# A change to a kernel

A Trainium2 kernel in raw Bass. Each change is traced through the code before it is run; then its result is given, and at the end why.

## The inputs

The reference program's inputs, by name, type and shape:

~~~text
x: float32 [16, 56, 128]
ctx_1024: float32 [16, 1500, 128]
fside_SxS2_0: float32 [56, 1500]
L0_attn_Wq: float32 [128, 128]
L0_attn_Wk: float32 [128, 128]
L0_attn_Wv: float32 [128, 128]
L0_attn_Wo: float32 [128, 128]
L0_xattn_W_q: float32 [128, 1024]
L0_xattn_W_k: float32 [128, 1024]
L0_xattn_W_v: float32 [128, 1024]
L0_xattn_W_out: float32 [1024, 128]
L0_xattn_b_out: float32 [128]
L0_ffn_gate_w: float32 [128, 8]
L0_ffn_w1: float32 [8, 128, 512]
L0_ffn_w2: float32 [8, 512, 128]
L1_attn_wq_c: float32 [128]
L1_attn_wq_b: float32 [128]
L1_attn_wk_c: float32 [128]
L1_attn_wk_b: float32 [128]
L1_attn_wv_c: float32 [128]
L1_attn_wv_b: float32 [128]
L1_attn_wo_c: float32 [128]
L1_attn_wo_b: float32 [128]
L1_xattn_W_q: float32 [128, 128]
L1_xattn_b_q: float32 [128]
L1_xattn_W_k: float32 [128, 128]
L1_xattn_b_k: float32 [128]
L1_xattn_W_v: float32 [128, 128]
L1_xattn_b_v: float32 [128]
L1_xattn_W_o: float32 [128, 128]
L1_xattn_b_o: float32 [128]
L1_ffn_Wg: float32 [128, 8]
L1_ffn_bg: float32 [8]
L1_ffn_Wt: float32 [128, 1]
L1_ffn_bt: float32 [1]
L1_ffn_W1: float32 [8, 128, 512]
L1_ffn_b1: float32 [8, 512]
L1_ffn_W2: float32 [8, 512, 128]
L1_ffn_b2: float32 [8, 128]
~~~

## The kernel

This version passes the check below. Parts that the changes do not touch are left out, as marked.

~~~python
import math
import numpy as np
import concourse.bass as bass
from concourse import mybir
from contextlib import ExitStack
B, S, D = 16, 56, 128
NTOK = B * S
HALF = NTOK // 2
QTOK = NTOK // 4
HB = B // 2
NH = 16
HQ = NH * S
NT = HQ // 128
HD = D // NH
XD = 64
S2 = 1500
KC = 125
NC = S2 // KC
KB = 500
NKB = S2 // KB
E = 8
FF = 512
NF = FF // 128
CAP = 2 * S // E
EPS = 1e-5
THRESHOLD = 0.125
PAIRS = B // 2
SIZES = (4, 3)
GA, TILES, UNITS = 4, 7, 21
QUAD = 4 * HD
WCOLS = E + 1
HL_COLS = 12 * S2 + 3 * HQ
KROWS = 3 * QUAD + 2
LATE_P = 5
LAG = 4
SCOLS = 256
# ... lines 37 to 42 stand in the diff
def decoder_kernel(nc, t, out):
    fp32, fp32r = mybir.dt.float32, mybir.dt.float32r
    ALU, ACT, AX = mybir.AluOpType, mybir.ActivationFunctionType, mybir.AxisListType.X
    ctx = ExitStack()
    with ctx:
        def sb(name, shape, dt=fp32):
            return ctx.enter_context(nc.sbuf_tensor(name, shape, dt))
        def sem(name):
            return ctx.enter_context(nc.semaphore(name))
        ident = sb("ident", [128, 128])
        ones = sb("ones", [128, 128])
# ... lines 54 to 68 left out
        gate_w = [sb(f"gate_w{l}", [128, WCOLS]) for l in range(2)]
        gate_b = sb("gate_b", [S, WCOLS])
        b1 = sb("b1", [128, 2, E * NF])
        b2 = sb("b2", [E, D])
        X_area = sb("X_area", [128, NTOK + LENT])
        X = X_area[:, 0:NTOK]
        QO_area = sb("QO_area", [128, B * HQ + LENT])
        QO = QO_area[:, LENT:LENT + B * HQ].rearrange("p (b q) -> p b q", b=B)
# ... lines 77 to 82 left out
        prob = [sb("prob_a", [128, 4, S2]), sb("prob_b", [128, 3, S2])]
# ... lines 84 to 88 left out
        inv_area = sb("inv_area", [128, 3 * 512])
        inv_cols = [inv_area[:, 0:512], inv_area[:, 512:512 + 384]]
        HL = sb("HL", [128, HL_COLS], fp32r)
        hl_taken = [0]
        def halved(rows, cols):
            at = hl_taken[0]
            hl_taken[0] += cols
            assert hl_taken[0] <= HL_COLS, hl_taken
            return HL[0:rows, at:at + cols]
# ... lines 98 to 100 left out
        w1 = [ctxT[:, i * FF:(i + 1) * FF] for i in range(2)]
        w2 = [ctxV[:, i * NF:(i + 1) * NF, :] for i in range(2)]
        hl_taken = [0]
        xn_hl = [halved(128, NTOK) for i in range(2)]
        w1_hl = [[halved(128, FF) for h in range(2)] for i in range(2)]
# ... lines 106 to 111 stand in the diff
            at = taken[0]
            taken[0] += cols
            assert taken[0] <= B * HQ
            return QO_flat[0:rows, at:at + cols]
# ... lines 116 to 127 left out
        gate = carve(S, B * WCOLS).rearrange("p (b e) -> p b e", b=B)
        gate2 = carve(S, B * E).rearrange("p (b e) -> p b e", b=B)
        routed = carve(S, B * E)
        gate_stat = carve(S, 4 * B).rearrange("p (k b) -> p k b", k=4)
        gT = carve(128, S)
# ... lines 133 to 138 stand in the diff
        taken = [0]
        late_out = carve(128, B * 4 * S)
        late_qHL = carve(3 * QUAD, 4 * NTOK).bitcast(fp32r).rearrange("p (j t) -> p j t", j=4)
# ... lines 142 to 156 left out
        XC, SQ, XN = (prob1[:, i * NTOK:(i + 1) * NTOK] for i in range(3))
        XN_pad = prob1[:, 2 * NTOK:3 * NTOK + 8]
        ln_scale = SQ[:, 0:QTOK]
        qk_fold = prob0[:, S2 + HQ:S2 + HQ + NH * 128].rearrange("p (h c) -> p h c", h=NH)
# ... lines 161 to 166 stand in the diff
        vo_kept = nc.dram_tensor("vo_kept", (128, NH * 128), fp32).ap()
# ... lines 168 to 170 left out
        PS = ctx.enter_context(nc.psum_tensor("PS", [128, 8, 512], fp32))
        PSF = PS[:, :, :].rearrange("p a b -> p (a b)")
        def two(bank):
            return PS[:, bank:bank + 2, 0:HALF]
        def half_of(x, h):
            return x[:, h * HALF:(h + 1) * HALF]
        def halves(x):
            return x.rearrange("p (a b) -> p a b", a=2)
        ld_x, ld_const, ld_sa, ld_sa1, ld_fold, ld_xa, ld_ffn, ld_bias = (
            sem(n) for n in ("ld_x", "ld_const", "ld_sa", "ld_sa1", "ld_fold", "ld_xa", "ld_ffn", "ld_bias"))
        out_done = sem("out_done")
        consts_set = sem("consts_set")
        x_ready = sem("x_ready")
        ln_mean, ln_centred, ln_squared, ln_var, ln_std, ln_inv, ln_spread, xn_ready = (
            sem(n) for n in ("ln_mean", "ln_centred", "ln_squared", "ln_var", "ln_std", "ln_inv", "ln_spread",
                             "xn_ready"))
        dve_step = sem("dve_step")
        pool_step = sem("pool_step")
        pool_count = [0]
        names = ("q v qkv vcopy kset vset scores sub exp tr trc pv norm out").split()
        sa = [{n: sem(f"sa{l}_{n}") for n in names} for l in range(2)]
        fold_mm, fold_ev, vo_out = sem("fold_mm"), sem("fold_ev"), sem("vo_out")
        names = ("q qp qpa qpd kspl vspl scores biased mx exp tr trh trc pv inv norm out").split()
        xa0 = {n: sem(f"xa0_{n}") for n in names}
        inv_out, ld_inv = ([sem(f"{n}{g}") for g in range(2)] for n in ("inv_out", "ld_inv"))
        ld_k = [sem("ld_k0")]
        ld_late = [sem(f"ld_late{i}") for i in range(2)]
        names = ("wqrep qp qhi qlo qset ones kmm khi klo stack vmm vev mxmm mx nmsplit nmtr nmcopy nmrow "
                 "sc exp pv padd sum norm wo out").split()
# ... lines 200 to 208 stand in the diff
            def link(self, eng, ins):
                ins.then_inc(dve_step, 1)
                self.count = self.count + 1
                eng.wait_ge(dve_step, self.count)
        def hold_clock(count):
            for i in range(count):
                nc.tensor.matmul(PS[:, 7, 0:HALF], mean_w[:, :], half_of(X, i % 2), start=True, stop=True)
        def norm_tensor(pe, n, between=None):
# ... lines 217 to 219 left out
            else:
                pe.wait_ge(x_ready, n)
# ... lines 222 to 260 left out
        def wait_past(eng, signal, b, back):
            if not isinstance(b, int) or b >= back:
                eng.wait_ge(signal, b - (back - 1))
# ... lines 264 to 583 left out
            def halve(hi, lo, x, last):
                nc.gpsimd.tensor_tensor(hi, x, once(x), ALU.mult).then_inc(pool_step, 1)
                pool_count[0] += 1
                pool.wait_ge(pool_step, pool_count[0])
                nc.gpsimd.tensor_tensor(lo, x, hi.bitcast(fp32), ALU.subtract).then_inc(last, 1)
# ... lines 589 to 699 left out
        def cross_vector(dve, chain):
# ... lines 701 to 744 left out
            def scale_out(b, g):
# ... lines 746 to 751 left out
                if g == 0:
# ... lines 753 to 755 left out
                    ins = nc.vector.tensor_tensor(slot[:, :, 3, SU:S], at[:, :, 4 * SU:128], inv[:, :, 4 * SU:128],
                                                  ALU.mult)
                else:
                    ins = nc.vector.tensor_tensor(
# ... lines 760 to 762 left out
                ins.then_inc(m["norm"], 1)
# ... lines 764 to 779 left out
            for b in range(B):
                phase(b, 1)
# ... lines 782 to 787 stand in the diff
            x = X[:, HALF - S:2 * HALF - S]
            nc.vector.scalar_tensor_tensor(x, PS[:, 1, 0:HALF], bias, x, ALU.add, ALU.add)
# ... lines 790 to 793 left out
            nc.vector.scalar_tensor_tensor(x, PS[:, 0, 0:S], bias, x, ALU.add, ALU.add).then_inc(x_ready, 1)
# ... lines 795 to 1059 left out
        def late_vector(dve, chain):
# ... lines 1061 to 1091 left out
            def rest():
                dve.wait_ge(ld_sa1, 16 * 8)
                nc.vector.tensor_copy(late_wq, xa_w[:, 0, :].rearrange("p (j a c) -> p j a c", j=4, a=1)
                                      .broadcast_to([128, 4, 3, QUAD])).then_inc(m["wqrep"], 1)
                for j in range(4):
                    dve.wait_ge(m["qhi"], j + 1)
                    low = slice(QUAD, 2 * QUAD)
# ... lines 1099 to 1115 left out
                dve.wait_ge(m["out"], 2)
# ... lines 1117 to 1131 stand in the diff
                nc.tensor.matmul(dst, a_hl[0], b_hl[1], start=False, stop=False)
# ... lines 1133 to 1139 stand in the diff
                                      [w[:, f * 128:(f + 1) * 128] for w in w1_hl[par]],
                                      [x[:, a * HALF:(a + 1) * HALF] for x in xn_hl], True, True)
# ... lines 1142 to 1148 stand in the diff
                for a in range(2):
                    at = f * NTOK + a * HALF
                    mm = three_passes(PS[:, 4 + a, 0:HALF],
                                      [w[:, f * 128:(f + 1) * 128] for w in w2_hl[par]],
# ... lines 1153 to 1162 stand in the diff
                                          start=True, stop=True)
                mm.then_inc(m["b2mm"], 1)
# ... lines 1165 to 1182 stand in the diff
                pool_count[0] = pool_count[0] + 1
# ... lines 1184 to 1227 stand in the diff
                act.wait_ge(m["hact"], NF * e + f + 1)
                wait_past(act, m["y"], NF * e + f, NF)
# ... lines 1230 to 1248 stand in the diff
                high(0, f - 1)
            keep_gates()
            for e in range(E):
                if e + 1 < E:
                    gelu(e + 1, 0)
                high(e, NF - 1)
# ... lines 1255 to 1327 stand in the diff
                nc.vector.tensor_tensor(hid_hl[1][:, at], hidden[:, f, :], hid_hl[0][:, at].bitcast(fp32),
                                        ALU.subtract).then_inc(m["hlo"], 1)
            def step(e):
                low(e, NF - 1)
                if e + 1 < E:
# ... lines 1333 to 1339 stand in the diff
                    low(e + 1, NF - 2)
                dve.wait_ge(m["ymul"], e + 1)
                ins = nc.vector.tensor_tensor(X[:, :], X[:, :], XC[:, :], ALU.add)
                if e + 1 < E:
# ... lines 1344 to 1350 stand in the diff
                low(0, f)
            for e in range(E):
# ... lines 1353 to 1355 left out
        def _(sp):
            sp.dma_start(X[:, :], t["x_T"]).then_inc(ld_x, 16)
# ... lines 1358 to 1367 left out
            sp.dma_start(gate_w[0][:, 0:E], t["L0_ffn_gate_w"]).then_inc(ld_ffn, 16)
            sp.dma_start(gate_w[1][:, 0:E], t["L1_ffn_Wg"]).then_inc(ld_ffn, 16)
            sp.dma_start(gate_w[1][:, E:WCOLS], t["L1_ffn_Wt"]).then_inc(ld_ffn, 16)
            sp.dma_start(gate_b[:, 0:E], t["L1_ffn_bg"].broadcast_to([S, E])).then_inc(ld_ffn, 16)
            sp.dma_start(gate_b[:, E:WCOLS], t["L1_ffn_bt"].broadcast_to([S, 1])).then_inc(ld_ffn, 16)
            sp.dma_start(b1[:, 1, :], t["b1_cols"]).then_inc(ld_ffn, 16)
            sp.dma_start(b2[:, :], t["L1_ffn_b2"]).then_inc(ld_ffn, 16)
            by_head = t["bias_sel"].rearrange("p (t i s) -> p t i s", t=4, i=4)
            for i in range(4):
                rows = slice(SU * i, SU * i + SU if i < 3 else 128)
# ... lines 1378 to 1380 left out
                rows = slice(SW * i, SW * i + SW)
# ... lines 1382 to 1389 left out
            sp.wait_ge(x_ready, 1)
            sp.dma_start(x_kept, X).then_inc(ld_x, 16)
            fside = t["fside_SxS2_0"]
            for i in range(4):
                sp.dma_start(bias_flat[SU * i:SU * i + SU, 0:2 * KB], fside[0:SU, 0:2 * KB]).then_inc(ld_bias, 16)
# ... lines 1395 to 1408 stand in the diff
        @block.gpsimd
        def _(pool):
# ... lines 1411 to 1420 stand in the diff
            act.dma_start(head_mask[:, :], t["head_mask"]).then_inc(ld_const, 16)
# ... lines 1422 to 1428 left out
            fold_scalar(act)
# ... lines 1430 to 1436 stand in the diff
            late_keys()
            self_scalar(act, 1)
# ... lines 1439 to 1445 stand in the diff
            norm_tensor(pe, 0)
            self_tensor(pe, 0, 0)
            norm_tensor(pe, 1)
# ... lines 1449 to 1462 stand in the diff
            nc.vector.memset(b1[:, 0, :], 0.0)
            nc.vector.memset(ones[:, :], 1.0)
# ... lines 1465 to 1468 left out
            for e in range(2):
                for hh in range(2):
                    at = 16 * e + 8 * hh
                    ins = nc.vector.memset(pair_mask[64 * hh:64 * hh + 64, e, at:at + 8], 1.0)
# ... lines 1473 to 1475 left out
            nc.vector.memset(prob[0][:, 0, :], 0.0).then_inc(consts_set, 1)
# ... lines 1477 to 1481 left out
            dve.wait_ge(ld_xa, 16 * XA_LOADS)
# ... lines 1483 to 1489 stand in the diff
            self_vector(dve, 1, chain)
# ... lines 1491 to 1497 stand in the diff
    x = {k: np.asarray(v) for k, v in inputs.items()}
    ch = np.arange(D)
# ... lines 1500 to 1546 left out
~~~

## The check

Each version is built for the chip and then run in the instruction-level simulator with its race detector on. The run must end, and the outputs must be finite and agree with the reference within bounds. A version can fail by a data race, a semaphore race, a deadlock, NaN or inf, wrong values, a read of memory that it has not written, or a refusal by the build. The simulator fills memory that was never written with NaN and refuses most reads of bytes that still belong to an earlier tile. The race detector takes semaphore waits and drains, with what follows from them, as order. Queue order serves between TensorE's matmuls and transposes, except in the row-tile case below; on another engine it does not order a compute instruction's write after an earlier compute instruction's read, whatever the distance. It also counts as data races, when nothing orders them, two engines on one PSUM bank and 32-partition quadrant, reads included; two matmuls from different row tiles of one tiling mode into one bank and quadrant; and two Pool instructions in which different Q7 cores both read or both write the same 16 partitions, the cores being counted from each operand's start partition. A wait on an engine's compute instruction covers its earlier compute instructions. Most reads of SBUF or PSUM bytes last written under another tensor's name are refused, padding included.

## Change 1, to the kernel above

~~~diff
--- before.py
+++ after.py
@@ -37,6 +37,9 @@
 CONST_LOADS = 4
 SA_LOADS, XA_LOADS, FFN_LOADS = 8, 13, 7
 SU, SW = 24, 32
+SLOTS = E * CAP
+PICKS = B * CAP
+WBUF = 4
 LENT = 1000 - HQ
 BIAS_LOADS = 18
 LOWEST = -3.4028234663852886e38
@@ -106,6 +109,15 @@
         w2_hl = [[halved(128, FF) for h in range(2)] for i in range(2)]
         hid_hl = [halved(128, NF * NTOK) for h in range(2)]
         hidden = prob[0][:, :, 0:NTOK]
+        hl_taken = [0]
+        sw1_hl, sw2_hl = ([[halved(128, FF) for h in range(2)] for i in range(WBUF)] for w in range(2))
+        xg_hl = [halved(128, E * PICKS) for h in range(2)]
+        sh_hl = [[halved(128, NF * PICKS + 32) for h in range(2)] for i in range(3)]
+        prob0_flat = prob[0][:, :, :].rearrange("p j n -> p (j n)")
+        sw1 = w1 + [prob0_flat[:, 2048 + i * FF:2048 + (i + 1) * FF] for i in range(2)]
+        sw2 = w2 + [prob0_flat[:, 3072 + i * FF:3072 + (i + 1) * FF].rearrange("p (g d) -> p g d", g=NF)
+                    for i in range(2)]
+        shid = [prob0_flat[:, 4096 + i * NF * PICKS:4096 + (i + 1) * NF * PICKS] for i in range(2)]
         QO_flat = QO[:, :, :].rearrange("p b q -> p (b q)")
         taken = [0]
         def carve(rows, cols):
@@ -133,6 +145,17 @@
         work, work2 = carve(128, 64), carve(128, 64)
         top8 = carve(128, 16).rearrange("p (r t) -> p r t", r=2)
         w_be = carve(128, S)
+        tok_rows = carve(S, B * D).rearrange("p (b d) -> p b d", b=B)
+        onehot = carve(S, B * SLOTS).rearrange("p (b e r) -> p b e r", b=B, e=E)
+        y_all = carve(128, B * SLOTS).rearrange("p (b e r) -> p b e r", b=B, e=E)
+        y_rows = carve(SLOTS, B * D).rearrange("p (b d) -> p b d", b=B)
+        scatter, slot_re, gate_re = (carve(SLOTS, NTOK) for i in range(3))
+        mask_T, slot = (carve(S, 128) for i in range(2))
+        slot_T = carve(128, S)
+        iota = inv_area[:, 1024:1024 + SLOTS].rearrange("p (e r) -> p e r", e=E)
+        iota_row = inv_area[0:1, 1024:1024 + SLOTS]
+        tri = [inv_area[0:S, at:at + S] for at in (1024 + SLOTS, 1024 + SLOTS + S)]
+        slot_col = inv_area[0:SLOTS, 1024 + SLOTS + 2 * S:1025 + SLOTS + 2 * S]
         prob0, prob1 = (prob[g][:, :, :].rearrange("p j n -> p (j n)") for g in range(2))
         hl_taken = [0]
         late_k = [halved(KROWS, 4 * S2) for i in range(3)]
@@ -161,6 +184,7 @@
         v_all = prob0[:, S2 + HQ:S2 + HQ + NH * 128]
         free = (ctxT[:, 0:1024], ctxV[:, :, :].rearrange("p c d -> p (c d)")[:, 0:1024],
                 prob1[:, 3 * NTOK + 8:3 * NTOK + 8 + 1024], prob0[:, S2 + HQ + NH * 128:S2 + HQ + NH * 128 + 1024])
+        slot_kept = nc.dram_tensor("slot_kept", (E * B, S), fp32).ap()
         gates_kept = [nc.dram_tensor(f"gates_kept{l}", (E * B, S), fp32).ap() for l in range(2)]
         inv_kept = [nc.dram_tensor(f"inv_kept{g}", (128, SIZES[g]), fp32).ap() for g in range(2)]
         x_kept = nc.dram_tensor("x_kept", (128, NTOK), fp32).ap()
@@ -200,9 +224,15 @@
         la = {n: sem(f"late_{n}") for n in names}
         ld_v = sem("ld_v")
         names = "logit gexp gsub gates gtr picked kept rows xsp w1sp w2sp h hact hhi hlo y ymul b2mm".split()
-        ff = [{n: sem(f"ff{l}_{n}") for n in names} for l in range(2)]
-        ld_w = [[sem(f"ld_w{l}{i}") for i in range(2)] for l in range(2)]
-        ld_gates = [[sem(f"ld_gates{l}{i}") for i in range(2)] for l in range(2)]
+        ff = {n: sem(f"ff_{n}") for n in names}
+        ld_w = [sem(f"ld_w{i}") for i in range(2)]
+        ld_gates = [sem(f"ld_gates{i}") for i in range(2)]
+        names = "mtc hot bank bankc xlo slots slc kept wbe scat h hact hhi hlo y yc ytcd out".split()
+        sf = {n: sem(f"sf_{n}") for n in names}
+        for n in "logit gexp gsub gates gtr picked w1sp w2sp".split():
+            sf[n] = ff[n]
+        ld_sw = ld_w + [sem(f"ld_sw{i}") for i in range(2, WBUF)]
+        ld_re = sem("ld_re")
         class Chain:
             def __init__(self):
                 self.count = 0
@@ -782,6 +812,7 @@
                 phase(b, 0)
             phase(B, 1)
             scale_out(B - 1, 1)
+            sparse_constants(dve, chain)
             bias = xa_bias[:, 4:5]
             dve.wait_ge(ld_x, 48)
             dve.wait_ge(m["out"], 1)
@@ -1117,15 +1148,268 @@
                 nc.vector.scalar_tensor_tensor(halves(X[:, :]), two(0), xa_bias[:, 3:4], halves(X[:, :]),
                                                ALU.add, ALU.add).then_inc(x_ready, 1)
             return first_keys, rest
-        def experts_tensor(pe, l, n):
-            m = ff[l]
-            ng = E if l == 0 else WCOLS
+        def picked_at(e):
+            first = min(e * PICKS, E * PICKS - 256)
+            return first, e * PICKS - first
+        def sparse_tensor(pe, n):
+            m = sf
             pe.wait_ge(xn_ready, 2 * n + 2)
-            if l == 0:
-                pe.wait_ge(ld_ffn, 16 * FFN_LOADS)
+            pe.wait_ge(ld_ffn, 16 * FFN_LOADS)
             for b in range(B):
-                mm = nc.tensor.matmul(PS[0:S, 6, b * ng:(b + 1) * ng], XN[:, b * S:(b + 1) * S],
-                                      gate_w[l][:, 0:ng], start=True, stop=True)
+                mm = nc.tensor.matmul(PS[0:S, 6, b * E:(b + 1) * E], XN[:, b * S:(b + 1) * S],
+                                      gate_w[0][:, 0:E], start=True, stop=True)
+            nc.tensor.matmul(PS[0:SLOTS, 6, 500:501], iota_row, ones[0:1, 0:1], start=True, stop=True)\
+                .then_inc(m["logit"], 1)
+            for b in range(B):
+                mm = nc.tensor.transpose(PS[0:S, b // 4, (b % 4) * 128:(b % 4 + 1) * 128],
+                                         XN[:, b * S:(b + 1) * S], ident[:, :])
+                if b % 4 == 3:
+                    mm.then_inc(m["bank"], 1)
+            hold_clock(2)
+            pe.wait_ge(m["gates"], 1)
+            nc.tensor.transpose(PS[:, 5, 0:S], routed, ident[0:S, 0:S]).then_inc(m["gtr"], 1)
+            hold_clock(3)
+            pe.wait_ge(m["picked"], 1)
+            nc.tensor.transpose(PS[0:S, 4, 64:192], work[:, 0:S], ident[:, :]).then_inc(m["slots"], 1)
+            pe.wait_ge(m["mtc"], 1)
+            nc.tensor.matmul(PS[0:S, 4, 192:320], tri[1], mask_T, start=True, stop=True).then_inc(m["slots"], 1)
+            hold_clock(1)
+            for i in range(4):
+                pe.wait_ge(m["bankc"], i + 1)
+                pe.wait_ge(m["hot"], i + 1)
+                for j in range(4):
+                    b = 4 * i + j
+                    mm = nc.tensor.matmul(PS[:, i, j * SLOTS:(j + 1) * SLOTS], tok_rows[:, b, :],
+                                          onehot[:, b, :, :].rearrange("p e r -> p (e r)"), start=True, stop=True)
+                mm.then_inc(m["bank"], 1)
+            nc.tensor.transpose(PS[:, 5, 320:320 + S], slot, ident[0:S, 0:S]).then_inc(m["slots"], 1)
+            def three_passes(dst, a_hl, b_hl, first, last):
+                nc.tensor.matmul(dst, a_hl[0], b_hl[0], start=first, stop=False)
+                nc.tensor.matmul(dst, a_hl[0], b_hl[1], start=False, stop=False)
+                return nc.tensor.matmul(dst, a_hl[1], b_hl[0], start=False, stop=last)
+            def hidden_product(e):
+                pe.wait_ge(m["w1sp"], e + 1)
+                if e == 0:
+                    pe.wait_ge(m["bankc"], 8)
+                    pe.wait_ge(m["xlo"], 4)
+                if e >= 2:
+                    pe.wait_ge(m["hact"], e - 1)
+                first, off = picked_at(e)
+                for f in range(NF):
+                    mm = three_passes(PS[:, 2 * (e % 2) + f // 2, (f % 2) * 256:(f % 2 + 1) * 256],
+                                      [w[:, f * 128:(f + 1) * 128] for w in sw1_hl[e % WBUF]],
+                                      [x[:, first:first + 256] for x in xg_hl], True, True)
+                mm.then_inc(m["h"], 1)
+            def output_product(e):
+                pe.wait_ge(m["w2sp"], e + 1)
+                pe.wait_ge(m["hlo"], e + 1)
+                if e == 1:
+                    pe.wait_ge(m["slc"], 1)
+                if e >= 2:
+                    pe.wait_ge(m["yc"], e - 1)
+                for f in range(NF):
+                    mm = three_passes(PS[:, 4 + e % 2, 0:256],
+                                      [w[:, f * 128:(f + 1) * 128] for w in sw2_hl[e % WBUF]],
+                                      [x[:, f * PICKS:f * PICKS + 256] for x in sh_hl[e % 3]], f == 0, f == NF - 1)
+                mm.then_inc(m["y"], 1)
+            hidden_product(0)
+            hidden_product(1)
+            for e in range(E):
+                if e + 2 < E:
+                    hidden_product(e + 2)
+                output_product(e)
+            pe.wait_ge(m["yc"], E)
+            for b in range(B):
+                mm = nc.tensor.transpose(PS[0:SLOTS, b // 4, (b % 4) * 128:(b % 4 + 1) * 128],
+                                         y_all[:, b, :, :].rearrange("p e r -> p (e r)"), ident[:, :])
+                if b % 4 == 3:
+                    mm.then_inc(m["bank"], 1)
+            pe.wait_ge(m["scat"], 1)
+            for b in range(B):
+                if b % 4 == 0:
+                    if b // 4 % 2:
+                        pe.wait_ge(m["ytcd"], b // 8 + 1)
+                    else:
+                        pe.wait_ge(m["bankc"], 8 + b // 8 + 1)
+                mm = nc.tensor.matmul(PS[:, 6 + b // HB, (b % HB) * S:(b % HB + 1) * S], y_rows[:, b, :],
+                                      scatter[:, b * S:(b + 1) * S], start=True, stop=True)
+                if b % HB == HB - 1:
+                    mm.then_inc(m["out"], 1)
+        def sparse_gpsimd(pool):
+            m = sf
+            def halve(hl, x, signal):
+                nc.gpsimd.tensor_tensor(hl[0], x, ones[:, 0:1].broadcast_to([128, FF]), ALU.mult)\
+                    .then_inc(pool_step, 1)
+                pool_count[0] = pool_count[0] + 1
+                pool.wait_ge(pool_step, pool_count[0])
+                nc.gpsimd.tensor_tensor(hl[1], x, hl[0].bitcast(fp32), ALU.subtract).then_inc(signal, 1)
+            pool.wait_ge(xa0["scores"], UNITS * B)
+            for e in range(E):
+                i = e % WBUF
+                pool.wait_ge(ld_sw[i], 32 * (e // WBUF + 1))
+                if e >= WBUF:
+                    pool.wait_ge(m["h"], e - WBUF + 1)
+                halve(sw1_hl[i], sw1[i], m["w1sp"])
+                if e >= WBUF:
+                    pool.wait_ge(m["y"], e - WBUF + 1)
+                halve(sw2_hl[i], sw2[i].rearrange("p g d -> p (g d)"), m["w2sp"])
+        def sparse_weights(sp, e):
+            i = e % WBUF
+            if e >= WBUF:
+                sp.wait_ge(sf["w2sp"], e - WBUF + 1)
+            elif e < 2:
+                sp.wait_ge(xa0["kspl"], B)
+                sp.wait_ge(xa0["vspl"], 3 * B)
+            else:
+                sp.wait_ge(xa0["tr"], 2 * NC * (B - 1) + 2 * NC)
+            sp.dma_start(sw1[i], t["L0_ffn_w1"][e:e + 1, :, :].rearrange("a c f -> (a c) f")).then_inc(ld_sw[i], 16)
+            sp.dma_start(sw2[i], t["L0_ffn_w2"][e:e + 1, :, :].rearrange("a (g p) d -> (a p) g d", p=128))\
+                .then_inc(ld_sw[i], 16)
+        def sparse_sync(sp):
+            m = sf
+            sp.wait_ge(m["wbe"], 1)
+            sp.dma_start(gates_kept[0], w_be).then_inc(m["kept"], 16)
+            sp.wait_ge(m["slc"], 1)
+            sp.dma_start(slot_kept, slot_T).then_inc(m["kept"], 16)
+            sp.wait_ge(m["kept"], 32)
+            for dst, kept in ((gate_re, gates_kept[0]), (slot_re, slot_kept)):
+                for e in range(E):
+                    sp.dma_start(dst[e * CAP:(e + 1) * CAP, :],
+                                 kept[e * B:(e + 1) * B, :].rearrange("(a b) s -> a (b s)", a=1)
+                                 .broadcast_to([CAP, NTOK])).then_inc(ld_re, 16)
+            sp.wait_ge(m["scat"], 1)
+        def sparse_scalar(act):
+            m = sf
+            act.wait_ge(m["gsub"], 1)
+            nc.scalar.activation(gate[:, :, 0:E], gate[:, :, 0:E], ACT.Exp).then_inc(m["gexp"], 1)
+            nc.scalar.preload_act_table(ACT.Gelu)
+            for i in range(4):
+                act.wait_ge(m["bank"], i + 1)
+                nc.scalar.activation(tok_rows[:, 4 * i:4 * i + 4, :],
+                                     PS[0:S, i, :].rearrange("p (b d) -> p b d", b=4), ACT.Copy)\
+                    .then_inc(m["bankc"], 1)
+            for i in range(4):
+                act.wait_ge(m["bank"], 4 + i + 1)
+                nc.scalar.activation(
+                    xg_hl[0].rearrange("p (e b r) -> p b e r", e=E, b=B)[:, 4 * i:4 * i + 4, :, :],
+                    PS[:, i, 0:4 * SLOTS].rearrange("p (b e r) -> p b e r", b=4, e=E), ACT.Copy).then_inc(m["bankc"], 1)
+            for e in range(E):
+                off = picked_at(e)[1]
+                act.wait_ge(m["h"], e + 1)
+                if e >= 2:
+                    act.wait_ge(m["hlo"], e - 1)
+                nc.scalar.activation(
+                    shid[e % 2].rearrange("p (f t) -> p f t", f=NF),
+                    PSF[:, 1024 * (e % 2):1024 * (e % 2 + 1)].rearrange("p (f t) -> p f t", f=NF)[:, :, off:off + PICKS],
+                    ACT.Gelu, bias=b1[:, 0, 0:1]).then_inc(m["hact"], 1)
+                act.wait_ge(m["hact"], e + 1)
+                if e >= 3:
+                    act.wait_ge(m["y"], e - 2)
+                nc.scalar.activation(sh_hl[e % 3][0][:, 0:NF * PICKS], shid[e % 2], ACT.Copy).then_inc(m["hhi"], 1)
+            nc.scalar.preload_act_table(ACT.Sqrt)
+            for i in (0, 2):
+                act.wait_ge(m["bank"], 8 + i + 1)
+                nc.scalar.activation(y_rows[:, 4 * i:4 * i + 4, :],
+                                     PS[0:SLOTS, i, :].rearrange("p (b d) -> p b d", b=4), ACT.Copy)\
+                    .then_inc(m["bankc"], 1)
+        def sparse_constants(dve, chain):
+            for r in range(CAP):
+                ins = nc.vector.memset(iota[:, :, r:r + 1], r + 1.0)
+            chain.link(dve, ins)
+            x, k = ident[0:S, 0:S], 1
+            for i in range(6):
+                y = tri[i % 2]
+                nc.vector.tensor_copy(y[:, 0:k], x[:, 0:k])
+                chain.link(dve, nc.vector.tensor_tensor(y[:, k:S], x[:, k:S], x[:, 0:S - k], ALU.add))
+                x, k = y, 2 * k
+        def sparse_vector(dve, chain):
+            m = sf
+            G = gate[:, :, 0:E]
+            by_expert = routed.rearrange("p (e b) -> p b e", e=E)
+            st = [gate_stat[:, k, :] for k in range(4)]
+            def per_batch(x):
+                return x.rearrange("p (b a) -> p b a", a=1).broadcast_to([S, B, E])
+            dve.wait_ge(m["logit"], 1)
+            chain.link(dve, nc.vector.tensor_copy(G, PS[0:S, 6, 0:B * E].rearrange("p (b e) -> p b e", b=B)))
+            chain.link(dve, nc.vector.tensor_reduce(st[0], G, AX, ALU.max))
+            nc.vector.tensor_tensor(G, G, per_batch(st[0]), ALU.subtract).then_inc(m["gsub"], 1)
+            rest = CAP - 8
+            chain.link(dve, nc.vector.memset(work[:, :], 2.0))
+            for i in range(3):
+                for h in range(2):
+                    ins = nc.vector.tensor_copy(sh_hl[i][h][:, NF * PICKS:NF * PICKS + 32], b1[:, 0, :])
+            chain.link(dve, ins)
+            dve.wait_ge(m["gexp"], 1)
+            chain.link(dve, nc.vector.tensor_reduce(st[1], G, AX, ALU.add))
+            chain.link(dve, nc.vector.reciprocal(st[2], st[1]))
+            nc.vector.tensor_tensor(by_expert, G, per_batch(st[2]), ALU.mult).then_inc(m["gates"], 1)
+            chain.link(dve, nc.vector.tensor_copy(slot_col, PS[0:SLOTS, 6, 500:501]))
+            dve.wait_ge(m["gtr"], 1)
+            chain.link(dve, nc.vector.tensor_copy(work[:, 0:S], PS[:, 5, 0:S]))
+            chain.link(dve, nc.vector.max(top8[:, 0, :], work[:, 0:S]))
+            chain.link(dve, nc.vector.match_replace(work2[:, 0:S], top8[:, 0, :], work[:, 0:S], -1.0))
+            chain.link(dve, nc.vector.tensor_copy(work2[:, S:64], work[:, S:64]))
+            chain.link(dve, nc.vector.max(top8[:, 1, :], work2[:, 0:S]))
+            chain.link(dve, nc.vector.memset(top8[:, 1, rest:8], 2.0))
+            chain.link(dve, nc.vector.match_replace(work[:, :], top8[:, 1, :], work2[:, :], -1.0))
+            nc.vector.tensor_scalar(work[:, 0:S], work[:, 0:S], -1.0, None, ALU.is_equal).then_inc(m["picked"], 1)
+            dve.wait_ge(m["picked"], 1)
+            nc.vector.tensor_tensor(w_be[:, :], PS[:, 5, 0:S], work[:, 0:S], ALU.mult).then_inc(m["wbe"], 1)
+            dve.wait_ge(m["slots"], 1)
+            nc.vector.tensor_copy(mask_T, PS[0:S, 4, 64:192]).then_inc(m["mtc"], 1)
+            dve.wait_ge(m["mtc"], 1)
+            dve.wait_ge(m["slots"], 2)
+            chain.link(dve, nc.vector.tensor_tensor(slot, PS[0:S, 4, 192:320], mask_T, ALU.mult))
+            taken_at = slot.rearrange("p (e b a) -> p b e a", e=E, a=1)
+            for i in range(4):
+                nc.vector.tensor_tensor(
+                    onehot[:, 4 * i:4 * i + 4, :, :],
+                    taken_at[:, 4 * i:4 * i + 4, :, :].broadcast_to([S, 4, E, CAP]),
+                    iota[0:S, :, :].rearrange("p (a e) r -> p a e r", a=1).broadcast_to([S, 4, E, CAP]),
+                    ALU.is_equal).then_inc(m["hot"], 1)
+            for i in range(4):
+                dve.wait_ge(m["bankc"], 4 + i + 1)
+                hi, lo = (x.rearrange("p (e b r) -> p b e r", e=E, b=B)[:, 4 * i:4 * i + 4, :, :] for x in xg_hl)
+                nc.vector.tensor_tensor(lo, PS[:, i, 0:4 * SLOTS].rearrange("p (b e r) -> p b e r", b=4, e=E),
+                                        hi.bitcast(fp32), ALU.subtract).then_inc(m["xlo"], 1)
+            dve.wait_ge(m["slots"], 3)
+            nc.vector.tensor_copy(slot_T, PS[:, 5, 320:320 + S]).then_inc(m["slc"], 1)
+            def low(e):
+                dve.wait_ge(m["hhi"], e + 1)
+                if e >= 3:
+                    dve.wait_ge(m["y"], e - 2)
+                nc.vector.tensor_tensor(sh_hl[e % 3][1][:, 0:NF * PICKS], shid[e % 2],
+                                        sh_hl[e % 3][0][:, 0:NF * PICKS].bitcast(fp32), ALU.subtract)\
+                    .then_inc(m["hlo"], 1)
+            def keep_output(e):
+                dve.wait_ge(m["y"], e + 1)
+                nc.vector.tensor_copy(y_all[:, :, e, :],
+                                      PS[:, 4 + e % 2, 0:PICKS].rearrange("p (b r) -> p b r", b=B))\
+                    .then_inc(m["yc"], 1)
+            low(0)
+            low(1)
+            for e in range(E):
+                keep_output(e)
+                if e + 2 < E:
+                    low(e + 2)
+                if e == 2:
+                    dve.wait_ge(ld_re, 16 * 2 * E)
+                    nc.vector.scalar_tensor_tensor(scatter, slot_re, slot_col, gate_re, ALU.is_equal, ALU.mult)\
+                        .then_inc(m["scat"], 1)
+            for i in (1, 3):
+                dve.wait_ge(m["bank"], 8 + i + 1)
+                nc.vector.tensor_copy(y_rows[:, 4 * i:4 * i + 4, :],
+                                      PS[0:SLOTS, i, :].rearrange("p (b d) -> p b d", b=4)).then_inc(m["ytcd"], 1)
+            for h in range(2):
+                dve.wait_ge(m["out"], h + 1)
+                ins = nc.vector.tensor_tensor(half_of(X, h), half_of(X, h), PS[:, 6 + h, 0:HALF], ALU.add)
+            ins.then_inc(x_ready, 1)
+        def experts_tensor(pe, n):
+            m = ff
+            pe.wait_ge(xn_ready, 2 * n + 2)
+            for b in range(B):
+                mm = nc.tensor.matmul(PS[0:S, 6, b * WCOLS:(b + 1) * WCOLS], XN[:, b * S:(b + 1) * S],
+                                      gate_w[1][:, :], start=True, stop=True)
             mm.then_inc(m["logit"], 1)
             def three_passes(dst, a_hl, b_hl, first, last):
                 nc.tensor.matmul(dst, a_hl[0], b_hl[0], start=first, stop=False)
@@ -1133,7 +1417,7 @@
                 return nc.tensor.matmul(dst, a_hl[1], b_hl[0], start=False, stop=last)
             def hidden_product(e, par, f):
                 if f == 0:
-                    pe.wait_ge(m["w1sp"], e + 1)
+                    pe.wait_ge(m["w1sp"], E + e + 1)
                 wait_past(pe, m["hact"], NF * e + f, 2)
                 for a in range(2):
                     mm = three_passes(PS[:, 2 * (f % 2) + a, 0:HALF],
@@ -1142,7 +1426,7 @@
                 mm.then_inc(m["h"], 1)
             def output_product(e, par, f):
                 if f == 0:
-                    pe.wait_ge(m["w2sp"], e + 1)
+                    pe.wait_ge(m["w2sp"], E + e + 1)
                     if e:
                         pe.wait_ge(m["ymul"], e)
                 pe.wait_ge(m["hlo"], NF * e + f + 1)
@@ -1153,10 +1437,10 @@
                                       [x[:, at:at + HALF] for x in hid_hl], f == 0, f == NF - 1)
                 mm.then_inc(m["y"], 1)
             def turn_gates():
-                pe.wait_ge(m["gates"], 1)
+                pe.wait_ge(m["gates"], 2)
                 nc.tensor.transpose(PS[:, 7, 0:S], routed, ident[0:S, 0:S]).then_inc(m["gtr"], 1)
             def output_bias():
-                pe.wait_ge(m["picked"], 1)
+                pe.wait_ge(m["picked"], 2)
                 pe.wait_ge(m["rows"], 16)
                 for a in range(2):
                     mm = nc.tensor.matmul(PS[:, 6 + a, 0:HALF], b2[:, :], w_rows[:, a * HALF:(a + 1) * HALF],
@@ -1165,18 +1449,18 @@
             pe.wait_ge(m["xsp"], 1)
             for f in range(NF):
                 hidden_product(0, 0, f)
-                if f == (1 if l == 0 else 3):
+                if f == 3:
                     turn_gates()
             for e in range(E):
-                if l == 1 and e == 2:
+                if e == 2:
                     output_bias()
                 for f in range(NF):
                     if e + 1 < E:
                         hidden_product(e + 1, (e + 1) % 2, f)
                     output_product(e, e % 2, f)
-        def experts_gpsimd(pool, l):
-            m = ff[l]
-            pool.wait_ge(x_ready, 2 if l == 0 else 5)
+        def experts_gpsimd(pool):
+            m = ff
+            pool.wait_ge(x_ready, 5)
             def halve(hl, x, signal):
                 nc.gpsimd.tensor_tensor(hl[0], x, ones[:, 0:1].broadcast_to([128, FF]), ALU.mult)\
                     .then_inc(pool_step, 1)
@@ -1184,44 +1468,39 @@
                 pool.wait_ge(pool_step, pool_count[0])
                 nc.gpsimd.tensor_tensor(hl[1], x, hl[0].bitcast(fp32), ALU.subtract).then_inc(signal, 1)
             def weights(e, par):
-                pool.wait_ge(ld_w[l][par], (e // 2 + 1) * 32 if isinstance(e, int) else (e - par) * 16 + 32)
+                pool.wait_ge(ld_w[par], E // WBUF * 32 + (e // 2 + 1) * 32)
                 wait_past(pool, m["h"], NF * e, NF + 1)
                 halve(w1_hl[par], w1[par], m["w1sp"])
                 wait_past(pool, m["y"], NF * e, NF + 1)
                 halve(w2_hl[par], w2[par].rearrange("p g d -> p (g d)"), m["w2sp"])
             for e in range(E):
                 weights(e, e % 2)
-        def experts_sync(sp, l):
-            m = ff[l]
+        def experts_sync(sp):
+            m = ff
             def load(e, par):
-                wait_past(sp, m["w2sp"], e, 2)
-                w1s = t["L0_ffn_w1" if l == 0 else "L1_ffn_W1"]
-                w2s = t["L0_ffn_w2" if l == 0 else "L1_ffn_W2"]
+                if e >= 2:
+                    sp.wait_ge(m["w2sp"], E + e - 1)
+                w1s, w2s = t["L1_ffn_W1"], t["L1_ffn_W2"]
                 sp.dma_start(w1[par], w1s[bass.ds(e, 1), :, :].rearrange("a c f -> (a c) f"))\
-                    .then_inc(ld_w[l][par], 16)
+                    .then_inc(ld_w[par], 16)
                 sp.dma_start(w2[par], w2s[bass.ds(e, 1), :, :].rearrange("a (g p) d -> (a p) g d", p=128))\
-                    .then_inc(ld_w[l][par], 16)
-            if l == 0:
-                sp.wait_ge(xa0["kspl"], B)
-                sp.wait_ge(xa0["vspl"], 3 * B)
-            else:
-                sp.wait_ge(la["vmm"], 3 * B)
-                sp.wait_ge(x_ready, 5)
+                    .then_inc(ld_w[par], 16)
+            sp.wait_ge(la["vmm"], 3 * B)
+            sp.wait_ge(x_ready, 5)
             for e in range(E):
                 load(e, e % 2)
-        def experts_scalar(act, l):
-            m = ff[l]
-            func = ACT.Gelu if l == 0 else ACT.Gelu_apprx_tanh
-            act.wait_ge(m["gsub"], 1)
-            ins = nc.scalar.activation(gate[:, :, 0:E], gate[:, :, 0:E], ACT.Exp)
-            if l == 1:
-                ins = nc.scalar.activation(gate[:, :, E:WCOLS], gate[:, :, E:WCOLS], ACT.Exp, scale=-1.0)
-            ins.then_inc(m["gexp"], 1)
+        def experts_scalar(act):
+            m = ff
+            func = ACT.Gelu_apprx_tanh
+            act.wait_ge(m["gsub"], 2)
+            nc.scalar.activation(gate[:, :, 0:E], gate[:, :, 0:E], ACT.Exp)
+            nc.scalar.activation(gate[:, :, E:WCOLS], gate[:, :, E:WCOLS], ACT.Exp, scale=-1.0)\
+                .then_inc(m["gexp"], 1)
             nc.scalar.preload_act_table(func)
             def gelu(e, f):
                 act.wait_ge(m["h"], NF * e + f + 1)
                 wait_past(act, m["hlo"], NF * e + f, NF)
-                bias = b1[:, l, bass.ds(e * NF + f, 1)]
+                bias = b1[:, 1, bass.ds(e * NF + f, 1)]
                 nc.scalar.activation(halves(hidden[:, f, :]), two(2 * (f % 2)), func, bias=bias)\
                     .then_inc(m["hact"], 1)
             def high(e, f):
@@ -1230,19 +1509,19 @@
                 nc.scalar.activation(hid_hl[0][:, f * NTOK:(f + 1) * NTOK], hidden[:, f, :], ACT.Copy)\
                     .then_inc(m["hhi"], 1)
             def keep_gates():
-                act.wait_ge(m["picked"], 1)
-                act.dma_start(gates_kept[l], w_be).then_inc(m["kept"], 16)
+                act.wait_ge(m["picked"], 2)
+                act.dma_start(gates_kept[1], w_be).then_inc(m["kept"], 16)
             def spread_gates(e):
                 if e == 0:
                     act.wait_ge(m["kept"], 16)
                 if e >= 2:
                     act.wait_ge(m["ymul"], e - 1)
                 act.dma_start(w_cols[:, e % 2, :].rearrange("p (b s) -> p b s", b=B),
-                              gates_kept[l][e * B:(e + 1) * B, :].rearrange("(a b) s -> a b s", a=1)
-                              .broadcast_to([128, B, S])).then_inc(ld_gates[l][e % 2], 16)
+                              gates_kept[1][e * B:(e + 1) * B, :].rearrange("(a b) s -> a b s", a=1)
+                              .broadcast_to([128, B, S])).then_inc(ld_gates[e % 2], 16)
             def bias_rows():
                 act.dma_start(w_rows.rearrange("e (b s) -> e b s", b=B),
-                              gates_kept[l].rearrange("(e b) s -> e b s", e=E)).then_inc(m["rows"], 16)
+                              gates_kept[1].rearrange("(e b) s -> e b s", e=E)).then_inc(m["rows"], 16)
             gelu(0, 0)
             for f in range(1, NF):
                 gelu(0, f)
@@ -1255,73 +1534,49 @@
                 if e == 0:
                     spread_gates(0)
                     spread_gates(1)
-                    if l == 1:
-                        bias_rows()
+                    bias_rows()
                 if 0 < e < E - 1:
                     spread_gates(e + 1)
                 if e + 1 < E:
                     for f in range(1, NF):
                         gelu(e + 1, f)
                         high(e + 1, f - 1)
-            if l == 0:
-                nc.scalar.preload_act_table(ACT.Sqrt)
-        def experts_vector(dve, l, chain):
-            m = ff[l]
-            ng = E if l == 0 else WCOLS
+        def experts_vector(dve, chain):
+            m = ff
             G = gate[:, :, 0:E]
             by_expert = routed.rearrange("p (e b) -> p b e", e=E)
             def per_batch(x):
                 return x.rearrange("p (b a) -> p b a", a=1).broadcast_to([S, B, E])
-            dve.wait_ge(xn_ready, 6 if l == 0 else 12)
+            dve.wait_ge(xn_ready, 12)
             chain.link(dve, nc.vector.tensor_copy(xn_hl[0], XN[:, :]))
             nc.vector.tensor_tensor(xn_hl[1], XN[:, :], xn_hl[0].bitcast(fp32), ALU.subtract).then_inc(m["xsp"], 1)
             st = [gate_stat[:, k, :] for k in range(4)]
-            dve.wait_ge(m["logit"], 1)
-            logits = PS[0:S, 6, 0:B * ng].rearrange("p (b e) -> p b e", b=B)
-            if l == 0:
-                chain.link(dve, nc.vector.tensor_copy(G, logits))
-            else:
-                chain.link(dve, nc.vector.tensor_tensor(
-                    gate[:, :, :], logits,
-                    gate_b[:, :].rearrange("p (a e) -> p a e", a=1).broadcast_to([S, B, WCOLS]), ALU.add))
+            dve.wait_ge(m["logit"], 2)
+            logits = PS[0:S, 6, 0:B * WCOLS].rearrange("p (b e) -> p b e", b=B)
+            chain.link(dve, nc.vector.tensor_tensor(
+                gate[:, :, :], logits,
+                gate_b[:, :].rearrange("p (a e) -> p a e", a=1).broadcast_to([S, B, WCOLS]), ALU.add))
             chain.link(dve, nc.vector.tensor_reduce(st[0], G, AX, ALU.max))
             nc.vector.tensor_tensor(G, G, per_batch(st[0]), ALU.subtract).then_inc(m["gsub"], 1)
-            dve.wait_ge(m["gexp"], 1)
+            dve.wait_ge(m["gexp"], 2)
             chain.link(dve, nc.vector.tensor_reduce(st[1], G, AX, ALU.add))
             chain.link(dve, nc.vector.reciprocal(st[2], st[1]))
-            if l == 0:
-                nc.vector.tensor_tensor(by_expert, G, per_batch(st[2]), ALU.mult).then_inc(m["gates"], 1)
-            else:
-                chain.link(dve, nc.vector.tensor_tensor(gate2[:, :, :], G, per_batch(st[2]), ALU.mult))
-                z = gate[:, :, E]
-                chain.link(dve, nc.vector.tensor_scalar(st[0], z, 1.0, None, ALU.add))
-                chain.link(dve, nc.vector.reciprocal(st[1], st[0]))
-                chain.link(dve, nc.vector.tensor_scalar(st[0], st[1], THRESHOLD, None, ALU.mult))
-                chain.link(dve, nc.vector.tensor_tensor(gate2[:, :, :], gate2[:, :, :], per_batch(st[0]),
-                                                        ALU.subtract))
-                chain.link(dve, nc.vector.tensor_scalar(gate2[:, :, :], gate2[:, :, :], 0.0, None, ALU.max))
-                chain.link(dve, nc.vector.tensor_reduce(st[1], gate2[:, :, :], AX, ALU.add))
-                chain.link(dve, nc.vector.tensor_scalar(st[2], st[1], 0.0, None, ALU.is_equal))
-                chain.link(dve, nc.vector.tensor_tensor(st[3], st[1], st[2], ALU.add))
-                chain.link(dve, nc.vector.reciprocal(st[0], st[3]))
-                nc.vector.tensor_tensor(by_expert, gate2[:, :, :], per_batch(st[0]), ALU.mult)\
-                    .then_inc(m["gates"], 1)
-            dve.wait_ge(m["gtr"], 1)
-            if l == 0:
-                rest = CAP - 8
-                chain.link(dve, nc.vector.memset(work[:, :], 2.0))
-                chain.link(dve, nc.vector.tensor_copy(gT[:, :], PS[:, 7, 0:S]))
-                chain.link(dve, nc.vector.tensor_copy(work[:, 0:S], gT[:, :]))
-                chain.link(dve, nc.vector.max(top8[:, 0, :], work[:, 0:S]))
-                chain.link(dve, nc.vector.match_replace(work2[:, 0:S], top8[:, 0, :], work[:, 0:S], -1.0))
-                chain.link(dve, nc.vector.tensor_copy(work2[:, S:64], work[:, S:64]))
-                chain.link(dve, nc.vector.max(top8[:, 1, :], work2[:, 0:S]))
-                chain.link(dve, nc.vector.memset(top8[:, 1, rest:8], 2.0))
-                chain.link(dve, nc.vector.match_replace(work[:, :], top8[:, 1, :], work2[:, :], -1.0))
-                chain.link(dve, nc.vector.tensor_scalar(work[:, 0:S], work[:, 0:S], -1.0, None, ALU.is_equal))
-                nc.vector.tensor_tensor(w_be[:, :], gT[:, :], work[:, 0:S], ALU.mult).then_inc(m["picked"], 1)
-            else:
-                nc.vector.tensor_copy(w_be[:, :], PS[:, 7, 0:S]).then_inc(m["picked"], 1)
+            chain.link(dve, nc.vector.tensor_tensor(gate2[:, :, :], G, per_batch(st[2]), ALU.mult))
+            z = gate[:, :, E]
+            chain.link(dve, nc.vector.tensor_scalar(st[0], z, 1.0, None, ALU.add))
+            chain.link(dve, nc.vector.reciprocal(st[1], st[0]))
+            chain.link(dve, nc.vector.tensor_scalar(st[0], st[1], THRESHOLD, None, ALU.mult))
+            chain.link(dve, nc.vector.tensor_tensor(gate2[:, :, :], gate2[:, :, :], per_batch(st[0]),
+                                                    ALU.subtract))
+            chain.link(dve, nc.vector.tensor_scalar(gate2[:, :, :], gate2[:, :, :], 0.0, None, ALU.max))
+            chain.link(dve, nc.vector.tensor_reduce(st[1], gate2[:, :, :], AX, ALU.add))
+            chain.link(dve, nc.vector.tensor_scalar(st[2], st[1], 0.0, None, ALU.is_equal))
+            chain.link(dve, nc.vector.tensor_tensor(st[3], st[1], st[2], ALU.add))
+            chain.link(dve, nc.vector.reciprocal(st[0], st[3]))
+            nc.vector.tensor_tensor(by_expert, gate2[:, :, :], per_batch(st[0]), ALU.mult)\
+                .then_inc(m["gates"], 1)
+            dve.wait_ge(m["gtr"], 2)
+            nc.vector.tensor_copy(w_be[:, :], PS[:, 7, 0:S]).then_inc(m["picked"], 1)
             def low(e, f):
                 dve.wait_ge(m["hhi"], NF * e + f + 1)
                 at = slice(f * NTOK, (f + 1) * NTOK)
@@ -1333,7 +1588,7 @@
                     for f in range(NF - 2):
                         low(e + 1, f)
                 dve.wait_ge(m["y"], NF * e + NF)
-                dve.wait_ge(ld_gates[l][e % 2], 16 * (e // 2 + 1))
+                dve.wait_ge(ld_gates[e % 2], 16 * (e // 2 + 1))
                 nc.vector.tensor_tensor(halves(XC[:, :]), two(4), halves(w_cols[:, e % 2, :]), ALU.mult)\
                     .then_inc(m["ymul"], 1)
                 if e + 1 < E:
@@ -1344,7 +1599,7 @@
                     chain.link(dve, ins)
                 else:
                     ins.then_inc(x_ready, 1)
-                if l == 1 and e == 2:
+                if e == 2:
                     dve.wait_ge(m["b2mm"], 1)
                     chain.link(dve, nc.vector.tensor_tensor(halves(X[:, :]), halves(X[:, :]), two(6), ALU.add))
             for f in range(NF - 1):
@@ -1395,14 +1650,18 @@
             sp.dma_start(bias_flat[4 * SU:128, 0:2 * KB], fside[SU:S, 0:2 * KB]).then_inc(ld_bias, 16)
             keep_fold(sp)
             cross_sync(sp)
+            for e in range(2):
+                sparse_weights(sp, e)
             take_fold(sp)
             sp.wait_ge(xa0["mx"], B * TILES)
             sp.dma_start(X, x_kept).then_inc(ld_x, 16)
             for w, name in enumerate(("sa1_q", "sa1_k", "sa1_v", "sa1_o", "xa1_q", "xa1_k", "xa1_v", "xa1_o")):
                 sp.dma_start(proj_w[:, w, :], t[name]).then_inc(ld_sa1, 16)
-            experts_sync(sp, 0)
+            for e in range(2, E):
+                sparse_weights(sp, e)
+            sparse_sync(sp)
             late_sync(sp)
-            experts_sync(sp, 1)
+            experts_sync(sp)
             sp.wait_ge(x_ready, 6)
             sp.dma_start(out, X[:, :]).then_inc(out_done, 16)
             sp.wait_ge(out_done, 16)
@@ -1411,10 +1670,10 @@
             pool.wait_ge(ld_const, 16 * CONST_LOADS)
             self_gpsimd(pool, 0)
             cross_gpsimd(pool)
-            experts_gpsimd(pool, 0)
+            sparse_gpsimd(pool)
             self_gpsimd(pool, 1)
             late_gpsimd(pool)
-            experts_gpsimd(pool, 1)
+            experts_gpsimd(pool)
         @block.scalar
         def _(act):
             act.dma_start(ident[:, :], t["ident"]).then_inc(ld_const, 16)
@@ -1430,7 +1689,7 @@
             cross_scalar(act)
             norm_scalar(act, 2)
             act.wait_ge(ld_ffn, 16 * FFN_LOADS)
-            experts_scalar(act, 0)
+            sparse_scalar(act)
             late_keys, late_rest = late_scalar(act)
             act.wait_ge(ld_xa, 16 * XA_LOADS)
             norm_scalar(act, 3)
@@ -1439,7 +1698,7 @@
             norm_scalar(act, 4)
             late_rest()
             norm_scalar(act, 5)
-            experts_scalar(act, 1)
+            experts_scalar(act)
         @block.tensor
         def _(pe):
             pe.wait_ge(ld_const, 16 * CONST_LOADS)
@@ -1449,14 +1708,14 @@
             fold_tensor(pe)
             cross_tensor(pe, 1)
             norm_tensor(pe, 2)
-            experts_tensor(pe, 0, 2)
+            sparse_tensor(pe, 2)
             late_keys, late_values, late_rest = late_tensor(pe)
             norm_tensor(pe, 3, late_keys)
             self_tensor(pe, 1, 3)
             norm_tensor(pe, 4, late_values)
             late_rest()
             norm_tensor(pe, 5)
-            experts_tensor(pe, 1, 5)
+            experts_tensor(pe, 5)
         @block.vector
         def _(dve):
             chain = Chain()
@@ -1483,7 +1742,7 @@
             cross_vector(dve, chain)
             norm_vector(dve, 2)
             dve.wait_ge(ld_ffn, 16 * FFN_LOADS)
-            experts_vector(dve, 0, chain)
+            sparse_vector(dve, chain)
             late_keys, late_rest = late_vector(dve, chain)
             norm_vector(dve, 3)
             late_keys()
@@ -1491,7 +1750,7 @@
             norm_vector(dve, 4)
             late_rest()
             norm_vector(dve, 5)
-            experts_vector(dve, 1, chain)
+            experts_vector(dve, chain)
 def kernel(**inputs):
     import concourse.bacc as bacc
     from concourse.bass_utils import run_bass_kernel_spmd
~~~

### Trace

1. The diff in order.
 - SLOTS = 112, PICKS = 224, WBUF = 4.
 - HL is carved again: four buffers of w1/w2 halves, xg_hl, three sh_hl. prob[0] gives sw1/sw2 buffers 2 and 3, and shid.
 - QO gets tok_rows, onehot, y_all, y_rows, scatter, slot_re, gate_re, mask_T, slot, slot_T. inv_area columns 1024 up get iota, tri, slot_col.
 - slot_kept is new DRAM. `ff` becomes one dict; `sf` shares eight of its semaphores; ld_sw shares ld_w; ld_re is new.
 - sparse_constants is called in cross_vector. Layer 0's experts become sparse_* on five queues; layer 1's lose `l`, with raised thresholds.
 - SP issues experts 0 and 1 before take_fold.

2. Does it fit? HL: 2·4·2·512 = 8192, plus 2·1792 = 3584, plus 6·928 = 5568, total 17344 of 20688. prob[0] has 6000 columns; shid ends at 4096 + 1792 = 5888. inv_area ends at 1249 of 1536. QO's new pieces are 2048+1792+1792+2048+2688+256+56 = 10680, and the printed older ones are 720. The total cannot be formed, because lines 116 to 127 are left out, but w_cols at 1792 and w_rows at 896 would give 14088 of 14336.

3. Constants. The tri loop runs k = 1, 2, 4, 8, 16, 32, so the window reaches 64 ≥ 56 and the last y is tri[1], an inclusive prefix sum. Is the unlinked `tensor_copy(y[:, 0:k]...)` ordered before the next trip? The linked tensor_tensor follows it on the same engine, and its wait covers earlier ones. iota is linked, and PE reaches iota_row through x_ready and xn_ready. Closed.

4. Gate counts. Layer 0 raises logit, gsub, gexp, gates, gtr, picked once each, and layer 1 waits for 2. w1sp and w2sp end layer 0 at 8; layer 1 waits E+e+1. ld_w[0] gets experts 0 and 4: 64; layer 1 waits 64 + 32(e//2+1). xsp, kept, rows, h, y in ff now start from zero, matching the unshifted waits.

5. Gate PSUM. Bank 6 holds logits and column 500; the second `start=True` clears bits, not data, as the Trainium skill's page on PSUM states, so the logits stay. DVE reads both before PE's next bank 6 write. Bank 5: gtr's transpose is read into work and w_be; PE next writes bank 5 after four hot increments, which follow w_be on DVE. Bank 4: mtc separates the mask transpose from the prefix product, and hot follows the slot read. hold_clock stays in bank 7.

6. Gather banks 0 to 3. PE writes four transposes into each bank, ACT empties them with bankc 1..4, and PE rewrites bank i after bankc i+1 and hot i+1. ACT then raises bankc 5..8 and DVE reads bank i after bankc 5+i. Can ACT and DVE meet on one bank? For i = 0 DVE reads bank 0 while ACT is already on bank 1. Hidden products wait bankc 8 and xlo 4. No collision.

7. Values. Unpicked slots give 0, which no iota value (1..14) equals. onehot, xg columns and y_all use (e, b, r) or (b, e, r) consistently; slot_T rows are (e b), matching `kept[e * B:(e + 1) * B, :]`; slot_col holds r+1. The gather therefore matches the scatter weight.

8. Are 256-column reads all written? hidden_product uses first = 0, 224, ..., 1344, then for e = 7 min(1568, 1536) = 1536, offset 32; all within 1792. output_product f = 3 reads 672..928, the last 32 being zeros copied from b1[:, 0, :] into each of six halves before gates. Closed.

9. Expert loop. Gelu e writes shid[e%2] after hlo e-1; low(e-2) had waited for hhi, so both readers are done. High e = 3 waits y 1, so sh_hl[0] is free; low(3) likewise. PE bank pair 2(e%2) is rewritten after hact e-1; bank 4+e%2 after yc e-1; e = 1 also waits slc. For e = 7: h 8, hlo 8, yc 6 are all reachable.

10. Deadlock? Weight 4 waits w2sp 1, weight 7 waits w2sp 4; Pool makes its first four without h or y. SP then reaches sparse_sync, needing wbe and slc, both raised before low(0). DVE at e = 2 waits ld_re 256 = 16 DMAs of 16. Pool at e = 4 needs h 1 and y 1, from PE with weights 0 and 1. No cycle.

11. DMA reads. kept reaches 32 only when both stores have landed, and all 256 of ld_re are awaited, so the partial counts that the Trainium skill's page on DMA warns of are not used. The w_be and slot_T reads finish before scat.

12. Tail. bank goes to 12; ACT copies 0 and 2 (bankc 9, 10), DVE 1 and 3 (ytcd 1, 2). PE at b = 0, 4, 8, 12 waits bankc 9, ytcd 1, bankc 10, ytcd 2. Banks 6 and 7 are read per half after out 1 and 2. x_ready rises once as before.

13. Early writers. Pool starts at `xa0["scores"]` = 336 instead of x_ready 2 and writes HL columns 0..8191 while the last pv may run. Do cross value halves lie there? Lines 98 to 100 are left out. SP writes prob0 2048..4095 after tr 384, when all probability transposes have completed; where take_fold puts its data is left out. Experts 0 and 1 keep the kspl and vspl waits, merely earlier. Legality: Pool touches only SBUF, and the one [1,112] by [1,1] product lies in one row tile.

14. Forecast: the printed protocol closes everywhere it can be followed. The riskiest access is Pool's early write of sw1_hl, guarded by `pool.wait_ge(xa0["scores"], UNITS * B)`, with prob0's weight loads next, guarded by tr. A data race there is the main residual risk; a pass is more likely.

Verdict before the run: it passes the check (chance of passing: 66 in 100).

### Result

The version passed the check. It also gave the right result on a Trainium2 chip.

## Why change 1 passed

A near version failed with a data race:

~~~text
PsumBankConflict: PSUM bank conflict (core 0): PE WRITE(PS) and the earlier DVE READ(PS) both use PSUM bank 5, partitions 0-31, and nothing orders them: the earlier instruction is DVE instruction #1431 and engine PE is only synchronized with DVE instructions through #1430.
Prior Instruction I-18384 : DVE TensorTensor wait:S[ff_picked]>=1 out=[dt.float32@QO_area_set+3456:[[14440, 128], [1, 56]]] in=[dt.float32@PS_set+2560:[[4096, 128], [1, 56]], dt.float32@QO_area_set+3312:[[14440, 128], [1, 56]]] op=AluOpType.mult  update:S[sf_wbe]++1
[cut]
~~~

From that version to this one:

~~~diff
--- before.py
+++ after.py
@@ -1171,7 +1171,7 @@
             hold_clock(3)
             pe.wait_ge(m["picked"], 1)
-            nc.tensor.transpose(PS[0:S, 5, 64:192], work[:, 0:S], ident[:, :]).then_inc(m["slots"], 1)
+            nc.tensor.transpose(PS[0:S, 4, 64:192], work[:, 0:S], ident[:, :]).then_inc(m["slots"], 1)
             pe.wait_ge(m["mtc"], 1)
-            nc.tensor.matmul(PS[0:S, 5, 192:320], tri[1], mask_T, start=True, stop=True).then_inc(m["slots"], 1)
+            nc.tensor.matmul(PS[0:S, 4, 192:320], tri[1], mask_T, start=True, stop=True).then_inc(m["slots"], 1)
             hold_clock(1)
             for i in range(4):
@@ -1204,4 +1204,6 @@
                 pe.wait_ge(m["w2sp"], e + 1)
                 pe.wait_ge(m["hlo"], e + 1)
+                if e == 1:
+                    pe.wait_ge(m["slc"], 1)
                 if e >= 2:
                     pe.wait_ge(m["yc"], e - 1)
@@ -1355,8 +1357,8 @@
             nc.vector.tensor_tensor(w_be[:, :], PS[:, 5, 0:S], work[:, 0:S], ALU.mult).then_inc(m["wbe"], 1)
             dve.wait_ge(m["slots"], 1)
-            nc.vector.tensor_copy(mask_T, PS[0:S, 5, 64:192]).then_inc(m["mtc"], 1)
+            nc.vector.tensor_copy(mask_T, PS[0:S, 4, 64:192]).then_inc(m["mtc"], 1)
             dve.wait_ge(m["mtc"], 1)
             dve.wait_ge(m["slots"], 2)
-            chain.link(dve, nc.vector.tensor_tensor(slot, PS[0:S, 5, 192:320], mask_T, ALU.mult))
+            chain.link(dve, nc.vector.tensor_tensor(slot, PS[0:S, 4, 192:320], mask_T, ALU.mult))
             taken_at = slot.rearrange("p (e b a) -> p b e a", e=E, a=1)
             for i in range(4):
@@ -1381,8 +1383,7 @@
                     .then_inc(m["hlo"], 1)
             def keep_output(e):
-                off = picked_at(e)[1]
                 dve.wait_ge(m["y"], e + 1)
                 nc.vector.tensor_copy(y_all[:, :, e, :],
-                                      PS[:, 4 + e % 2, off:off + PICKS].rearrange("p (b r) -> p b r", b=B))\
+                                      PS[:, 4 + e % 2, 0:PICKS].rearrange("p (b r) -> p b r", b=B))\
                     .then_inc(m["yc"], 1)
             low(0)
~~~

The tightest place is PSUM bank 5 just after `picked`. DVE reads it twice: the copy into `work[:, 0:S]`, and then `nc.vector.tensor_tensor(w_be[:, :], PS[:, 5, 0:S], work[:, 0:S], ALU.mult)`, which is issued after the instruction that raises `picked`. PE, released by `pe.wait_ge(m["picked"], 1)`, writes at once.

In the near version that write went to `PS[0:S, 5, 64:192]`. The message names the pair's DVE side: the TensorTensor that waits on `ff_picked` and raises `sf_wbe`, reading bank 5. PE was synchronized only one instruction short of it. Different columns do not help, since the check counts bank and quadrant. The PE side is likely the mask transpose.

Here the transpose and the prefix product use bank 4. PE next writes bank 5 with the `slot` transpose, after `pe.wait_ge(m["hot"], i + 1)`; the `hot` increments follow the `w_be` instruction on DVE, and a wait covers earlier ones.

The near diff also adds `pe.wait_ge(m["slc"], 1)` at `e == 1`, ahead of the first product into bank 5. The order after the `slot_T` read does not depend on it: `pe.wait_ge(m["hlo"], e + 1)` already covers that read, because DVE issues `low(0)` and `low(1)` after it.

The trace in hindsight. The forecast was right. Step 5 decided it: it followed both bank 5 reads to the `hot` waits and put the mask work in bank 4; step 9 added the `slc` wait. Step 13, and part of step 2, rested on left-out lines (the cross value halves, `take_fold`, the QO total); the result settles those doubts for the simulator's run, and the chip gave the right values. Step 12's counts hold: `bankc` 9 and 10, `ytcd` 1 and 2. Step 2's sums also hold: 17344 of 20688 in HL, 5888 of 6000 in prob[0]. One detail of step 10 is false: `y` 1 needs weight 2 as well as weights 0 and 1, because PE issues `hidden_product(2)`, which waits for `w1sp` 3, before `output_product(0)`. Weight 2 is among the four that Pool makes without `h` or `y`, so there is still no cycle.

To carry over. When a matmul or transpose is placed in a PSUM bank that another engine reads, check that its wait covers the last read of that bank and quadrant, not just the instruction that raised the awaited semaphore; other columns do not separate them.
